# A change to a kernel

A Trainium2 kernel in Tile for eight cores. Each change is traced through the code before it is run; then its result is given, and at the end why.

## The inputs

From the reference program:

~~~python
kernel_name = 'mk_prb_d1_jaxref_r4_2c641e'
~~~

The reference program's inputs, by name, type and shape, before any split over the cores:

~~~text
L0_attn_x: bfloat16 [4, 2048, 256]
L0_attn_Wq: bfloat16 [256, 256]
L0_attn_bq: bfloat16 [256]
L0_attn_Wk: bfloat16 [256, 256]
L0_attn_bk: bfloat16 [256]
L0_attn_Wv: bfloat16 [256, 256]
L0_attn_bv: bfloat16 [256]
L0_ffn_g1: bfloat16 [256]
L0_ffn_Wq: bfloat16 [256, 256]
L0_ffn_Wdkv: bfloat16 [256, 128]
L0_ffn_Wuk: bfloat16 [128, 256]
L0_ffn_Wuv: bfloat16 [128, 256]
L0_ffn_Wo: bfloat16 [256, 256]
L0_ffn_g2: bfloat16 [256]
L0_ffn_gate_w: bfloat16 [256, 8]
L0_ffn_w1: bfloat16 [8, 256, 512]
L0_ffn_w2: bfloat16 [8, 512, 256]
~~~

## The kernel

This version passes the check below.

~~~python
import contextlib
import ml_dtypes
import numpy as np
import concourse.bass as bass
from concourse import mybir
from concourse.kernels.custom_comms.mesh import tile_mesh_allgather_device
BF = mybir.dt.bfloat16
FP = mybir.dt.float32
HF = mybir.dt.float16
U32 = mybir.dt.uint32
I32 = mybir.dt.int32
ET = mybir.EngineType
ACT = mybir.ActivationFunctionType
OP = mybir.AluOpType
AX = mybir.AxisListType
CEN = 67.0
def input_shard_spec():
    return {"L0_attn_x": (("core_a", "core_b"), None, None)}
def _tables():
    r = np.arange(64)
    pm = np.zeros((2, 128, 64), np.float32)
    for h in range(2):
        pm[h, :64] = r[:, None] <= r[None, :]
        pm[h, 64:] = r[:, None] <= r[None, :] - (1 - h)
    pm = pm.astype(ml_dtypes.bfloat16)
    sm = np.zeros((2, 128, 2, 2, 64), np.float32)
    n = np.arange(128)
    for h in range(2):
        for kb in range(2):
            key = 64 * kb + r
            sm[h, :, kb, 0] = key[None, :] <= n[:, None]
            sm[h, :, kb, 1] = key[None, :] <= n[:, None] - (1 - h)
    sm = ((sm - 1.0) * 30000.0).reshape(2, 128, 256).astype(np.float16)
    p = np.arange(128)
    same = p[:, None] // 16 == p[None, :] // 16
    ch = np.zeros((128, 280), np.float16)
    ch[:, 0:128] = np.eye(128)
    ch[:, 128:256] = same
    ch[:, 256:272] = p[:, None] % 16 == np.arange(16)[None, :]
    ch[:, 272:280] = p[:, None] // 16 == np.arange(8)[None, :]
    cf = np.zeros((128, 9), np.float32)
    cf[16::32, 0] = 1.0
    cf[17::32, 0] = 1.0
    cf[:, 1:9] = np.arange(8)
    return pm, sm, ch, cf
class K:
    pass
def kernel(tc, ins, outs):
    nc = tc.nc
    out = outs[0]
    x = ins["L0_attn_x"]
    pm_np, sm_np, ch_np, cf_np = _tables()
    pid = nc.partition_id()
    h = pid % 2
    oh = 1 - h
    with contextlib.ExitStack() as es:
        cst = es.enter_context(tc.sbuf_pool(name="cst", bufs=1))
        per = es.enter_context(tc.sbuf_pool(name="per", bufs=1))
        wk = es.enter_context(tc.sbuf_pool(name="wk", bufs=2))
        lp = es.enter_context(tc.sbuf_pool(name="lp", bufs=1))
        ps_s = es.enter_context(tc.psum_pool(name="ps_s", bufs=2))
        ps_a = es.enter_context(tc.psum_pool(name="ps_a", bufs=1))
        ps_m = es.enter_context(tc.psum_pool(name="ps_m", bufs=3))
        dr = es.enter_context(tc.tile_pool(name="dr", bufs=1, space=bass.MemoryType.DRAM))
        def misc(shape, dt=FP):
            return ps_m.tile(shape, dt, name="m", tag="m")
        xv = x.rearrange("o (p n two) d -> n (o p) two d", n=128, two=2)
        xr = per.tile([128, 8, 256], BF, name="xr")
        xos = {}
        def load_x(G):
            xos[G] = wk.tile([128, 2, 256], BF, name="xo", tag="xo")
            for t_, e in ((xr[:, 2 * G:2 * G + 2], h), (xos[G][:], oh)):
                nc.sync.dma_start(out=t_, in_=xv[:, 2 * G:2 * G + 2, bass.ds(e, 1), :].rearrange("n p o d -> n p (o d)"))
        load_x(0)
        ch = cst.tile([128, 280], HF, name="ch")
        nc.scalar.dma_start(out=ch[:], in_=nc.inline_tensor(ch_np, name="c_ch")[:, :])
        ident, bt, delta, tsel = ch[:, 0:128], ch[:, 128:256], ch[:, 256:272], ch[:, 272:280]
        cf = cst.tile([128, 9], FP, name="cf")
        nc.scalar.dma_start(out=cf[:], in_=nc.inline_tensor(cf_np, name="c_cf")[:, :])
        kbias, iota8 = cf[:, 0:1], cf[:, 1:9]
        g1 = cst.tile([128, 2], BF, name="g1")
        nc.scalar.dma_start(out=g1[:], in_=ins["L0_ffn_g1"].rearrange("(k p) -> p k", p=128))
        wd = cst.tile([128, 2, 128], BF, name="wd")
        nc.scalar.dma_start(out=wd[:], in_=ins["L0_ffn_Wdkv"].rearrange("(k p) d -> p k d", p=128))
        wtmp = wk.tile([128, 3, 256], BF, name="wtmp", tag="ev", bufs=1)
        wq = wtmp[:, 0:2]
        nc.scalar.dma_start(out=wq, in_=ins["L0_ffn_Wq"].rearrange("(k p) d -> p k d", p=128))
        wuk = wtmp[:, 2]
        nc.scalar.dma_start(out=wuk, in_=ins["L0_ffn_Wuk"][:, :])
        sm = cst.tile([128, 256], HF, name="sm")
        smd = nc.inline_tensor(sm_np, name="c_sm")
        nc.sync.dma_start(out=sm[:], in_=smd[bass.ds(h, 1), :, :].rearrange("o p c -> (o p) c"))
        wuv = cst.tile([128, 256], BF, name="wuv")
        nc.scalar.dma_start(out=wuv[:], in_=ins["L0_ffn_Wuv"][:, :])
        pm = cst.tile([128, 64], BF, name="pm")
        pmd = nc.inline_tensor(pm_np, name="c_pm")
        nc.sync.dma_start(out=pm[:], in_=pmd[bass.ds(h, 1), :, :].rearrange("o p c -> (o p) c"))
        load_x(1)
        aw = {}
        ab = {}
        for s in "qkv":
            aw[s] = cst.tile([128, 2, 256], BF, name="aw" + s)
            nc.sync.dma_start(out=aw[s][:], in_=ins["L0_attn_W" + s].rearrange("(k p) d -> p k d", p=128))
            ab[s] = wk.tile([128, 256], BF, name="ab" + s, tag="x2" if s != "v" else "u2")
            nc.sync.dma_start(out=ab[s][:], in_=ins["L0_attn_b" + s].rearrange("(o c) -> o c", o=1).to_broadcast([128, 256]))
        wo = cst.tile([128, 2, 256], BF, name="wo")
        nc.sync.dma_start(out=wo[:], in_=ins["L0_ffn_Wo"].rearrange("(k p) d -> p k d", p=128))
        g2 = cst.tile([128, 2], BF, name="g2")
        nc.sync.dma_start(out=g2[:], in_=ins["L0_ffn_g2"].rearrange("(k p) -> p k", p=128))
        gw = cst.tile([128, 2, 8], BF, name="gw")
        nc.sync.dma_start(out=gw[:], in_=ins["L0_ffn_gate_w"].rearrange("(k p) d -> p k d", p=128))
        w1 = cst.tile([128, 8, 2, 512], BF, name="w1")
        w2 = cst.tile([128, 8, 4, 256], BF, name="w2")
        for e in range(8):
            nc.sync.dma_start(out=w1[:, e], in_=ins["L0_ffn_w1"][e].rearrange("(k p) d -> p k d", p=128))
            nc.sync.dma_start(out=w2[:, e], in_=ins["L0_ffn_w2"][e].rearrange("(k p) d -> p k d", p=128))
        neg = cst.tile([128, 8], FP, name="neg")
        wkp = cst.tile([128, 16, 32], BF, name="wkp")
        wqp = cst.tile([128, 2, 16, 32], BF, name="wqp")
        amat = [per.tile([128, 4, 4, 32], HF, name=f"amat{i}") for i in range(2)]
        g1f = cst.tile([128, 2], FP, name="g1f")
        zero = cst.tile([128, 136], HF, name="zero")
        va = per.tile([128, 16, 16, 17], HF, name="va")
        g2f = cst.tile([128, 2], FP, name="g2f")
        btb = cst.tile([128, 128], BF, name="btb")
        tselb = cst.tile([128, 8], BF, name="tselb")
        def prep_early():
            nc.gpsimd.memset(neg[:], -0.5)
            nc.gpsimd.memset(wqp[:], 0.0)
            nc.vector.memset(wkp[:], 0.0)
            for a in amat:
                nc.vector.memset(a[:], 0.0)
                nc.vector.memset(a[:, :, :, 17:18], -CEN)
            nc.vector.memset(qz[0][:].rearrange("p a b c -> p (a b c)").bitcast(FP), 0.0)
        def prep_weights():
            nc.vector.tensor_copy(g1f[:], g1[:])
            nc.vector.tensor_copy(wkp[:, :, 0:16], wuk.rearrange("p (h d) -> p h d", d=16))
            nc.scalar.copy(wqp[:, :, :, 0:16], wq.rearrange("p k (h d) -> p k h d", d=16))
        def prep_late():
            nc.gpsimd.memset(zero[:], 0.0)
            nc.gpsimd.memset(va[:, :, :, 16:17], 1.0)
            yield
            nc.gpsimd.memset(qz[1][:].rearrange("p a b c -> p (a b c)").bitcast(FP), 0.0)
            yield
            nc.gpsimd.tensor_copy(g2f[:], g2[:])
            nc.gpsimd.tensor_copy(btb[:], bt)
            nc.gpsimd.tensor_copy(tselb[:], tsel)
            yield
        xn = per.tile([128, 8, 256], HF, name="xn")
        kT = per.tile([128, 4, 16, 128], HF, name="kT")
        qz = [per.tile([128, 4, 4, 256], HF, name=f"qz{i}") for i in range(2)]
        S = [K() for _ in range(4)]
        def evac(eng, out, in_, scale=None, bias=None):
            if eng == "a":
                if scale is None and bias is None:
                    nc.scalar.copy(out, in_)
                else:
                    nc.scalar.activation(out, in_, ACT.Identity, bias=0.0 if bias is None else bias, scale=1.0 if scale is None else scale)
            elif scale is not None:
                nc.vector.tensor_scalar(out, in_, scale, None, op0=OP.mult)
            elif bias is not None:
                nc.vector.tensor_scalar(out, in_, bias, None, op0=OP.add)
            else:
                nc.vector.tensor_copy(out, in_)
        def norm(G):
            o = S[G]
            if G in (1, 2):
                load_x(G + 1)
            xs = [xr[:, 2 * G], xr[:, 2 * G + 1], xos[G][:, 0], xos[G][:, 1]]
            mv = wk.tile([128, 4, 2], FP, name="mv", tag="mv")
            for i in range(4):
                st = wk.tile([128, 6], FP, name="st", tag="st")
                nc.vector.bn_stats(st[:], xs[i])
                nc.vector.bn_aggr(mv[:, i], st[:])
                if i % 2:
                    yield
            t = wk.tile([128, 2, 4], FP, name="t", tag="t")
            r = wk.tile([128, 2, 4], FP, name="r", tag="r")
            nb = wk.tile([128, 2, 4], FP, name="nb", tag="nb")
            nc.vector.tensor_scalar(t[:, 0], mv[:, :, 1], 1.0 + 1e-6, 1e-11, op0=OP.mult, op1=OP.add)
            nc.vector.tensor_scalar(t[:, 1], mv[:, :, 1], 1e-5, None, op0=OP.add)
            nc.gpsimd.tensor_tensor(out=r[:].rearrange("p a b -> p (a b)"), in0=t[:].rearrange("p a b -> p (a b)"), in1=neg[:], op=OP.pow)
            yield
            for a in range(2):
                nc.vector.scalar_tensor_tensor(out=nb[:, a], in0=mv[:, :, 0], scalar=-1.0, in1=r[:, a], op0=OP.mult, op1=OP.mult)
            us = []
            for i in range(4):
                u = wk.tile([128, 256], HF, name="u", tag="u", bufs=4)
                eng = nc.gpsimd if (G or i == 3) else nc.vector
                eng.tensor_scalar(u[:], xs[i], r[:, 0, i:i + 1], nb[:, 0, i:i + 1], op0=OP.mult, op1=OP.add)
                us.append(u)
            for p in range(2):
                nc.gpsimd.tensor_scalar(xn[:, 2 * G + p], xr[:, 2 * G + p, :], r[:, 1, p:p + 1], nb[:, 1, p:p + 1], op0=OP.mult, op1=OP.add)
            yield
            yield
            pt = misc([128, 2, 4, 128], HF)
            for i in range(4):
                for k in range(2):
                    nc.tensor.transpose(pt[:, k, i, :], us[i][:, 128 * k:128 * k + 128], ident)
            o.hT = wk.tile([128, 2, 512], HF, name="hT", tag="hT", bufs=1)
            for k in range(2):
                evac("da"[k], o.hT[:, k], pt[:, k].rearrange("p a b -> p (a b)"), scale=g1f[:, k:k + 1])
            yield
        def setup(G):
            hT = S[G].hT
            cT = wk.tile([128, 4, 2, 64], HF, name="cT", tag="cT", bufs=1)
            qT = wk.tile([128, 4, 256], HF, name="qT", tag="qT", bufs=1)
            pc = misc([128, 512])
            for k in range(2):
                nc.tensor.matmul(pc[:], lhsT=wd[:, k, :], rhs=hT[:, k], start=(k == 0), stop=(k == 1))
            evac("d", cT[:].rearrange("p a o c -> p o a c"), pc[:].rearrange("p (o a c) -> p o a c", o=2, c=64))
            for g2_ in range(2):
                pq = misc([128, 2, 256])
                for gg in range(2):
                    g = 2 * g2_ + gg
                    for k in range(2):
                        nc.tensor.matmul(pq[:, gg], lhsT=wqp[:, k, 4 * g:4 * g + 4, :].rearrange("p a c -> p (a c)"), rhs=hT[:, k, 0:256], start=(k == 0), stop=(k == 1))
                evac("ad"[g2_], qT[:, 2 * g2_:2 * g2_ + 2, :], pq[:], scale=0.25)
                yield
            for g in range(4):
                pk = misc([128, 512])
                nc.tensor.matmul(pk[:], lhsT=wkp[:, 4 * g:4 * g + 4, :].rearrange("p a c -> p (a c)"), rhs=cT[:].rearrange("p a o c -> p (a o c)"), start=True, stop=True)
                evac("ad"[g % 2], kT[:, g, 4 * G:4 * G + 4, :].rearrange("p a c -> p (a c)"), pk[:], bias=kbias)
                yield
            def sample(p, j):
                a = amat[p % 2]
                ss = ps_s.tile([128, 4, 128], FP, name="s", tag="s") if G == 0 else misc([128, 4, 128])
                if p == 0:
                    nc.tensor.matmul(ss[:], lhsT=ident, rhs=sm[:, None, 0:128].to_broadcast([128, 4, 128]), start=True, stop=False, skip_group_check=True)
                for g in range(4):
                    nc.tensor.matmul(ss[:, g], lhsT=qT[32 * j:32 * j + 18, g, 128 * (p % 2):128 * (p % 2) + 128], rhs=kT[32 * j:32 * j + 18, g, 0, :], start=(p != 0), stop=True, skip_group_check=True)
                nc.vector.tensor_reduce(out=a[:, :, j, 16], in_=ss[:], axis=AX.X, op=OP.max, negate=True)
            def augment(p):
                pa = misc([128, 4, 128])
                for g in range(4):
                    nc.tensor.matmul(pa[:, g, :], lhsT=amat[p % 2][:, g].rearrange("p a c -> p (a c)"), rhs=ident, start=True, stop=True)
                qp = qT[:, :, 128 * (p % 2):128 * (p % 2) + 128]
                nc.vector.tensor_tensor(qp, qp, pa[:], op=OP.add)
                if G == 0:
                    for j in range(4):
                        e = (nc.scalar.copy, nc.scalar.copy, nc.gpsimd.tensor_copy, nc.gpsimd.tensor_copy)[j] if p == 0 else (nc.vector.tensor_copy, nc.scalar.copy, nc.vector.tensor_copy, nc.vector.tensor_copy)[j]
                        e(qz[0][32 * j:32 * j + 32, j, :, 128 * p:128 * p + 128], qT[32 * j:32 * j + 32, :, 128 * p:128 * p + 128])
            def value(k2):
                pv = misc([128, 2, 256])
                for kk in range(2):
                    nc.tensor.matmul(pv[:, kk], lhsT=cT[:, 2 * k2 + kk].rearrange("p o c -> p (o c)"), rhs=wuv[:], start=True, stop=True)
                kb = 4 * G + 2 * k2
                evac("a", va[:, kb:kb + 2, :, 0:16], pv[:].rearrange("p k (h d) -> p k h d", d=16))
            for j in range(4):
                sample(2 * G, j)
                yield
            for j in range(4):
                sample(2 * G + 1, j)
                if j == 1:
                    augment(2 * G)
                yield
            value(0)
            yield
            value(1)
            yield
            augment(2 * G + 1)
            S[G].qT = qT
            yield
        def publish(G):
            for j in range(4):
                nc.sync.dma_start(out=qz[G % 2][32 * j:32 * j + 32, j], in_=S[G].qT[32 * j:32 * j + 32])
            yield
        rl = per.tile([128, 4, 4, 8], FP, name="rl")
        atts = {}
        pend = []
        accs = {}
        def scores(G, s, ti, last, parts):
            ncol = sum(c for _, _, c in parts)
            ss = ps_s.tile([128, 2, 2, 256], FP, name="s", tag="s")
            pp = wk.tile([128, 2, 2, 256], BF, name="pp", tag="pp", bufs=4)
            o = 0
            for kb, q0, c in parts:
                for b in range(2):
                    w = slice(64 * b, 64 * b + 64) if G == 3 else slice(0, 128)
                    nc.tensor.matmul(ss[:, b, :, o:o + c], lhsT=kT[w, s, kb, :], rhs=qz[G % 2][w, 2 * b:2 * b + 2, s, q0:256], start=True, stop=True, skip_group_check=True)
                o += c
            nc.scalar.activation(pp[:, :, :, :ncol], ss[:, :, :, :ncol], ACT.Exp)
            o = 0
            for kb, q0, c in parts:
                if kb >= 4 * G:
                    nc.gpsimd.tensor_tensor(out=pp[:, :, :, o:o + 64].rearrange("p a b c -> p (a b) c"), in0=pp[:, :, :, o:o + 64].rearrange("p a b c -> p (a b) c"), in1=pm[:, None, :].to_broadcast([128, 4, 64]), op=OP.mult)
                o += c
            return pp
        def values(G, s, ti, last, parts, pp):
            if ti == 0:
                acc = ps_a.tile([128, 2, 2, 2, 17], FP, name="acc", tag="acc")
                accs[0] = acc
                nc.tensor.matmul(acc[:].rearrange("p a b c d -> p (a b c d)"), lhsT=ident, rhs=zero[:], start=True, stop=False, skip_group_check=True)
            acc = accs[0]
            o = 0
            for kb, q0, c in parts:
                q = q0
                while q < 256:
                    qe = (q // 128 + 1) * 128
                    m = qe - q
                    for b in range(2):
                        for jj in range(2):
                            nc.tensor.matmul(acc[128 - m:128, q // 128, b, jj, :], lhsT=pp[:, b, jj, o + q - q0:o + qe - q0], rhs=va[:, kb, 4 * s + 2 * b + jj, :], start=False, stop=last, skip_group_check=True)
                    q = qe
                o += c
            if last:
                att = atts[G]
                rv = rl[:, G, s, :].rearrange("p (x j) -> p x j", x=2)
                av = acc[:].rearrange("p x b j d -> p x (b j) d")
                nc.vector.reciprocal(rv, av[:, :, :, 16])
                nc.vector.tensor_tensor(att[:, :, 64 * s:64 * s + 64].rearrange("p x (j d) -> p x j d", j=4), av[:, :, :, 0:16], rv.unsqueeze(3).to_broadcast([128, 2, 4, 16]), op=OP.mult)
        def flush(n):
            while len(pend) > n:
                values(*pend.pop(0))
        flags = {}
        def check(G):
            ok = wk.tile([128, 32], FP, name="ok", tag="ok")
            nc.vector.tensor_scalar(ok[:], rl[:, G].rearrange("p a b -> p (a b)"), 1e-33, None, op0=OP.is_ge)
            flags[G] = wk.tile([128, 1], HF, name="mn", tag="mn")
            nc.vector.tensor_reduce(out=flags[G][:], in_=ok[:], axis=AX.X, op=OP.min)
        def count(G):
            cnt = misc([1, 1])
            nc.tensor.matmul(cnt[:], lhsT=flags[G][:], rhs=va[:, 0, 0, 16:17], start=True, stop=True)
            flags[G] = wk.tile([1, 1], I32, name="ci", tag="ci")
            nc.vector.tensor_copy(flags[G][:], cnt[:])
        def guard(G, after=None):
            v = nc.values_load(flags[G][0:1, 0:1], min_val=0, max_val=128)
            with tc.If(v < 128):
                redo(G)
                if after is not None:
                    after()
        def redo(G):
            z = qz[G % 2]
            fam = wk.tile([128, 4, 4, 32], HF, name="fam", tag="yo", bufs=1)
            nc.vector.memset(fam[:], 0.0)
            madd = wk.tile([128, 448], HF, name="madd", tag="md")
            nc.vector.memset(madd[:, 0:192], -30000.0)
            nc.vector.tensor_scalar(madd[:, 192:256], pm[:], -1.0, 30000.0, op0=OP.add, op1=OP.mult)
            nc.vector.memset(madd[:, 256:448], 0.0)
            def peaks(a):
                q0 = 128 * a
                def peak(g, kb, diag):
                    ss = misc([128, 4, 128])
                    if diag is not None:
                        nc.tensor.matmul(ss[:], lhsT=ident, rhs=sm[:, None, 128 * diag:128 * diag + 128].to_broadcast([128, 4, 128]), start=True, stop=False, skip_group_check=True)
                    for j in range(4):
                        nc.tensor.matmul(ss[:, j], lhsT=z[:, j, bass.ds(g, 1), bass.ds(q0, 128)].rearrange("p o q -> p (o q)"), rhs=kT[:, bass.ds(g, 1), bass.ds(kb, 1), :].rearrange("p o r k -> p (o r k)"), start=diag is None, stop=True, skip_group_check=True)
                    rm = wk.tile([128, 4], FP, name="rm", tag="rm")
                    nc.vector.tensor_reduce(out=rm[:], in_=ss[:], axis=AX.X, op=OP.max, negate=True)
                    f = fam[:, bass.ds(g, 1), :, 16].rearrange("p o j -> p (o j)")
                    if diag == 0:
                        nc.vector.tensor_copy(f, rm[:])
                    else:
                        nc.vector.tensor_tensor(f, f, rm[:], op=OP.min)
                with tc.For_i(0, 4) as g:
                    peak(g, 2 * a + 4 * G, 0)
                    peak(g, 2 * a + 4 * G + 1, 1)
                    if G or a:
                        with tc.For_i(0, 2 * a + 4 * G) as kb:
                            peak(g, kb, None)
                pa = misc([128, 4, 128])
                for g in range(4):
                    nc.tensor.matmul(pa[:, g, :], lhsT=fam[:, g].rearrange("p a c -> p (a c)"), rhs=ident, start=True, stop=True)
                for j in range(4):
                    w = slice(32 * j, 32 * j + 32)
                    zz = z[w, j, :, bass.ds(q0, 128)]
                    nc.vector.tensor_tensor(zz, zz, pa[w], op=OP.add)
            if G:
                with tc.For_i(0, 2) as a:
                    peaks(a)
            else:
                peaks(0)
                peaks(1)
            with tc.For_i(0, 4) as s:
                acc = misc([128, 2, 2, 2, 17])
                nc.tensor.matmul(acc[:].rearrange("p a b c d -> p (a b c d)"), lhsT=ident, rhs=zero[:], start=True, stop=False, skip_group_check=True)
                def unit(kb, mask):
                    ss = ps_s.tile([128, 2, 2, 256], FP, name="s", tag="s")
                    pp = wk.tile([128, 2, 2, 256], BF, name="pp", tag="ev", bufs=1)
                    for b in range(2):
                        nc.tensor.matmul(ss[:, b], lhsT=kT[:, bass.ds(s, 1), bass.ds(kb, 1), :].rearrange("p o r k -> p (o r k)"), rhs=z[:, 2 * b:2 * b + 2, bass.ds(s, 1), :].rearrange("p b o q -> p b (o q)"), start=True, stop=mask is None, skip_group_check=True)
                        if mask is not None:
                            nc.tensor.matmul(ss[:, b], lhsT=ident, rhs=mask[:, None, :].to_broadcast([128, 2, 256]), start=False, stop=True, skip_group_check=True)
                    nc.scalar.activation(pp[:], ss[:], ACT.Exp)
                    for x_ in range(2):
                        for b in range(2):
                            for jj in range(2):
                                nc.tensor.matmul(acc[:, x_, b, jj, :], lhsT=pp[:, b, jj, 128 * x_:128 * x_ + 128], rhs=va[:, bass.ds(kb, 1), bass.ds(4 * s + 2 * b + jj, 1), :].rearrange("p o r d -> p (o r d)"), start=False, stop=False, skip_group_check=True)
                if G:
                    with tc.For_i(0, 4 * G) as kb:
                        unit(kb, None)
                with tc.For_i(0, 4) as i:
                    unit(i + 4 * G, madd[:, bass.ds(192 - 64 * i, 256)])
                rv = wk.tile([128, 2, 4], FP, name="rv", tag="rv")
                av = acc[:].rearrange("p x b j d -> p x (b j) d")
                nc.vector.reciprocal(rv[:], av[:, :, :, 16])
                nc.vector.tensor_tensor(atts[G][:, :, bass.ds(64 * s, 64)].rearrange("p x (j d) -> p x j d", j=4), av[:, :, :, 0:16], rv[:].unsqueeze(3).to_broadcast([128, 2, 4, 16]), op=OP.mult)
        def mla_units(G):
            units = [[(kb, 0, 256)] for kb in range(4 * G)]
            return units + [[(4 * G, 0, 256)], [(4 * G + 1, 64, 192), (4 * G + 3, 192, 64)], [(4 * G + 2, 128, 128)]]
        def mla(G):
            atts[G] = wk.tile([128, 2, 256], HF, name="att", tag="att", bufs=3)
            units = mla_units(G)
            for s in range(4):
                for ti, parts in enumerate(units):
                    a = (G, s, ti, ti == len(units) - 1, parts)
                    if len(pend) == 2 and pend[0][2] > 0 and all(kb < 4 * pend[0][0] for kb, _, _ in pend[0][4]):
                        flush(1)
                    pend.append(a + (scores(*a),))
                    if G and s == 0 and ti == 2:
                        check(G - 1)
                    if G and s == 0 and ti == 4:
                        count(G - 1)
                    if G and s == 0 and ti == 6:
                        guard(G - 1)
                    yield
                    flush(2)
                    yield
        l0 = per.tile([128, 8, 256], HF, name="l0")
        L = K()
        L.q8 = [lp.tile([128, 32, 16], HF, name=f"q8{i}") for i in range(2)]
        L.k8 = [lp.tile([128, 32, 16], HF, name=f"k8{i}") for i in range(2)]
        L.bds = [{s: lp.tile([128, 32, 8, 16], HF, name=f"bd{s}{i}") for s in "qkv"} for i in range(2)]
        L.dd = {s: dr.tile([1024, 256], HF, name="d" + s) for s in "qkv"}
        L.src = {s: L.dd[s][:].rearrange("g (a b) -> a g b", b=16) for s in "qkv"}
        L.R = lp.tile([128, 16, 128], HF, name="R")
        def l0_clear():
            for i in range(2):
                for s in "qkv":
                    for t in range(0, 32, 8):
                        nc.gpsimd.memset(L.bds[i][s][:, t:t + 8].rearrange("p a b c -> p (a b c)").bitcast(FP), 0.0)
                        yield
        def l0_proj(G):
            xnT = wk.tile([128, 2, 256], HF, name="xnT", tag="xnT", bufs=1)
            pt = misc([128, 2, 2, 128], HF)
            for ii in range(2):
                for k in range(2):
                    nc.tensor.transpose(pt[:, k, ii, :], xn[:, 2 * G + ii, 128 * k:128 * k + 128], ident)
            evac("a", xnT[:], pt[:].rearrange("p k a b -> p k (a b)"))
            yield
            yield
            for i, s in enumerate("qkv"):
                sb = wk.tile([128, 2, 256], HF, name="sb", tag="sb")
                pq = misc([128, 2, 256])
                w = "p (i d) -> p d i" if s != "v" else "p (d i) -> p d i"
                for m in range(2):
                    for k in range(2):
                        nc.tensor.matmul(pq[:, m], lhsT=xnT[:, k, 128 * m:128 * m + 128], rhs=aw[s][:, k, :].rearrange(w, d=16), start=(k == 0), stop=(k == 1))
                nc.vector.tensor_tensor(sb[:].rearrange("p m (d i) -> p m d i", d=16), pq[:].rearrange("p m (d i) -> p m d i", d=16), ab[s][:].rearrange(w, d=16).unsqueeze(1).to_broadcast([128, 2, 16, 16]), op=OP.add)
                nc.sync.dma_start(out=L.dd[s][256 * G:256 * G + 256, :].rearrange("(m p) c -> p m c", p=128), in_=sb[:])
                yield
        def l0_fetch(qt):
            for t in range(8):
                for s in "qkv":
                    src = L.src[s][:, 128 * t + 32 * qt:128 * t + 32 * qt + 32, :]
                    nc.sync.dma_start(out=L.bds[qt % 2][s][16 * t:16 * t + 16, :, t, :], in_=src)
                    if s != "v":
                        nc.sync.dma_start(out=(L.q8 if s == "q" else L.k8)[qt % 2][16 * t:16 * t + 16], in_=src)
        Q = [K() for _ in range(4)]
        def sweep(qt, o, s, r, **kw):
            for gi in range(32):
                nc.tensor.matmul(o[:, gi, :], lhsT=L.bds[qt % 2][s][:, gi].rearrange("p a b -> p (a b)"), rhs=r(gi), stop=True, skip_group_check=True, **kw)
                if gi % 8 == 7:
                    yield
        def l0_max(qt):
            s8 = misc([128, 32, 16])
            yield from sweep(qt, s8, "q", lambda gi: L.k8[qt % 2][:, gi, :], start=True)
            nm = wk.tile([128, 32], FP, name="nm", tag="nm")
            nc.vector.tensor_reduce(out=nm[:], in_=s8[:], axis=AX.X, op=OP.max, negate=True)
            Q[qt].md = wk.tile([128, 32, 16], HF, name="md", tag="md")
            nc.vector.tensor_tensor(Q[qt].md[:], nm[:].unsqueeze(2).to_broadcast([128, 32, 16]), delta[:, None, :].to_broadcast([128, 32, 16]), op=OP.mult)
            yield
        def l0_exp(qt):
            st8 = misc([128, 32, 16])
            nc.tensor.matmul(st8[:].rearrange("p a b -> p (a b)"), lhsT=bt, rhs=Q[qt].md[:].rearrange("p a b -> p (a b)"), start=True, stop=False, skip_group_check=True)
            yield from sweep(qt, st8, "k", lambda gi: L.q8[qt % 2][:, gi, :], start=False)
            Q[qt].pt8 = wk.tile([128, 32, 16], BF, name="pt8", tag="pt8")
            nc.scalar.activation(Q[qt].pt8[:], st8[:], ACT.Exp, scale=0.25)
            yield
        def l0_out(qt):
            pt8 = Q[qt].pt8
            o8 = misc([128, 32, 16])
            yield from sweep(qt, o8, "v", lambda gi: pt8[:, gi, :], start=True)
            nc.vector.tensor_copy(L.R[:, :, 32 * qt:32 * qt + 32].rearrange("p i g -> p g i"), o8[:])
            if qt % 2 == 0:
                L.dn = wk.tile([8, 16, 64], HF, name="dn", tag="hT", bufs=1)
            dn = misc([8, 512])
            nc.tensor.matmul(dn[:], lhsT=tselb[:], rhs=pt8[:].rearrange("p a b -> p (a b)"), start=True, stop=True)
            o = 32 * (qt % 2)
            nc.scalar.copy(L.dn[:, :, o:o + 32].rearrange("p i g -> p g i"), dn[:].rearrange("p (g i) -> p g i", i=16))
            yield
        def l0_recip(qt):
            h0 = 32 * (qt - 1)
            pd = misc([128, 16, 8], HF)
            for i in range(16):
                nc.tensor.transpose(pd[h0:h0 + 64, i, :], L.dn[:, i, :], ident[0:8, 0:8])
            nc.vector.reciprocal(rd[h0:h0 + 64], pd[h0:h0 + 64])
            yield
        rd = per.tile([128, 16, 8], FP, name="rd")
        def l0_finish():
            for hh in range(2):
                pt = misc([128, 8, 128], HF)
                for i in range(8):
                    nc.tensor.transpose(pt[:, i, :], L.R[:, 8 * hh + i, :], ident)
                for i in range(8):
                    ii = 8 * hh + i
                    nc.vector.tensor_tensor(l0[:, :, 16 * ii:16 * ii + 16], pt[:, i, :].rearrange("p (t d) -> p t d", d=16), rd[:, ii, :].unsqueeze(2).to_broadcast([128, 8, 16]), op=OP.mult)
                    if i % 2:
                        yield
        ow = out.rearrange("b (p n two) d -> b n p (two d)", n=128, two=2)
        ov = out.rearrange("b (p n two) d -> b n two p d", n=128, two=2)
        def moe_tiles(G, bbs):
            T = K()
            n = len(bbs)
            T.G, T.bbs, T.n = G, bbs, n
            T.tT = wk.tile([128, 2, n, 128], HF, name="tT", tag="tT")
            T.ya = wk.tile([128, n, 256], FP, name="ya", tag="ya")
            T.comb = wk.tile([128, n, 8], FP, name="comb", tag="comb")
            return T
        def front(T):
            G, bbs, n = T.G, T.bbs, T.n
            att = atts[G]
            aTs, x2s, u2s = [], [], []
            for i, bb in enumerate(bbs):
                pt = misc([128, 2, 128], HF)
                for k in range(2):
                    nc.tensor.transpose(pt[:, k, :], att[:, bb, 128 * k:128 * k + 128], ident)
                aT = wk.tile([128, 2, 128], HF, name="aT", tag="aT")
                evac("da"[i], aT[:], pt[:])
                aTs.append(aT)
            yield
            for i, bb in enumerate(bbs):
                pw = misc([128, 256])
                for k in range(2):
                    nc.tensor.matmul(pw[:], lhsT=aTs[i][:, k, :], rhs=wo[:, k, :], start=(k == 0), stop=(k == 1))
                x2 = wk.tile([128, 256], FP, name="x2", tag="x2")
                nc.vector.tensor_tensor(x2[:], pw[:], xn[:, 2 * G + bb], op=OP.add)
                x2s.append(x2)
            yield
            ms = wk.tile([128, n], FP, name="ms", tag="ms")
            rq = wk.tile([128, n], FP, name="rq", tag="rq")
            mv = wk.tile([128, n, 2], FP, name="mv2", tag="mv2")
            for i in range(n):
                st = wk.tile([128, 6], FP, name="st2", tag="st2")
                nc.vector.bn_stats(st[:], x2s[i][:])
                nc.vector.bn_aggr(mv[:, i], st[:])
            nc.vector.tensor_tensor(ms[:], mv[:, :, 0], mv[:, :, 0], op=OP.mult)
            nc.vector.scalar_tensor_tensor(out=ms[:], in0=ms[:], scalar=1e-6, in1=mv[:, :, 1], op0=OP.add, op1=OP.add)
            nc.gpsimd.tensor_tensor(out=rq[:], in0=ms[:], in1=neg[:, 0:n], op=OP.pow)
            for i, bb in enumerate(bbs):
                nc.gpsimd.tensor_tensor(out=T.ya[:, i], in0=x2s[i][:], in1=xr[:, 2 * G + bb, :], op=OP.add)
            yield
            yield
            for i in range(n):
                u2 = wk.tile([128, 256], HF, name="u2", tag="u2")
                nc.vector.tensor_scalar(u2[:], x2s[i][:], rq[:, i:i + 1], None, op0=OP.mult)
                u2s.append(u2)
            yield
            pt2 = misc([128, 2, n, 128], HF)
            for i in range(n):
                for k in range(2):
                    nc.tensor.transpose(pt2[:, k, i, :], u2s[i][:, 128 * k:128 * k + 128], ident)
            for k in range(2):
                evac("ad"[k], T.tT[:, k].rearrange("p a b -> p (a b)"), pt2[:, k].rearrange("p a b -> p (a b)"), scale=g2f[:, k:k + 1])
            yield
        def route(T):
            n = T.n
            pl = misc([128, n, 8])
            for i in range(n):
                for k in range(2):
                    nc.tensor.matmul(pl[:, i], lhsT=T.tT[:, k, i], rhs=gw[:, k, :], start=(k == 0), stop=(k == 1))
            lg = wk.tile([128, n, 8], FP, name="lg", tag="lg")
            nc.vector.tensor_copy(lg[:], pl[:])
            mx = wk.tile([128, n, 8], FP, name="mx", tag="mx")
            ix = wk.tile([128, n, 8], U32, name="ix", tag="ix")
            for i in range(n):
                nc.vector.max(mx[:, i], lg[:, i])
            for i in range(n):
                nc.vector.max_index(ix[:, i], mx[:, i], lg[:, i])
            e2 = wk.tile([128, 4, n], FP, name="e2", tag="e2")
            nc.vector.tensor_tensor(e2[:, 0], mx[:, :, 1], mx[:, :, 0], op=OP.subtract)
            if n == 1:
                nc.scalar.activation(e2[:, 0], e2[:, 0], ACT.Tanh, scale=0.5)
            else:
                nc.scalar.activation(e2[:, 0], e2[:, 0], ACT.Exp)
            ixf = wk.tile([128, n, 2], FP, name="ixf", tag="ixf")
            nc.vector.tensor_copy(ixf[:], ix[:, :, 0:2])
            yield
            if n == 1:
                nc.vector.tensor_scalar(e2[:, 2], e2[:, 0], -0.5, 0.5, op0=OP.mult, op1=OP.add)
                nc.vector.tensor_scalar(e2[:, 3], e2[:, 0], 0.5, 0.5, op0=OP.mult, op1=OP.add)
            else:
                nc.vector.tensor_scalar(e2[:, 1], e2[:, 0], 2.0, 2.0, op0=OP.mult, op1=OP.add)
                nc.vector.reciprocal(e2[:, 2], e2[:, 1])
                nc.vector.tensor_tensor(e2[:, 3], e2[:, 0], e2[:, 2], op=OP.mult)
            cb = wk.tile([128, n, 2, 8], FP, name="cb", tag="cb")
            for r in range(2):
                for i in range(n):
                    nc.vector.tensor_scalar(cb[:, i, r], iota8, ixf[:, i, r:r + 1], e2[:, 2 + r, i:i + 1], op0=OP.is_equal, op1=OP.mult)
            nc.vector.tensor_tensor(T.comb[:], cb[:, :, 0], cb[:, :, 1], op=OP.add)
            yield
        def experts(T):
            n = T.n
            w = 128 * n
            def down(e, hs):
                py = misc([128, n, 256])
                for i in range(n):
                    for m in range(4):
                        nc.tensor.matmul(py[:, i, :], lhsT=hs[:, m, 128 * i:128 * i + 128], rhs=w2[:, e, m, :], start=(m == 0), stop=(m == 3))
                for i in range(n):
                    nc.vector.scalar_tensor_tensor(out=T.ya[:, i], in0=py[:, i, :], scalar=T.comb[:, i, e:e + 1], in1=T.ya[:, i], op0=OP.mult, op1=OP.add)
            prev = []
            gates = route(T)
            for e in range(8):
                hs = wk.tile([128, 4, w], HF, name="hs", tag="hs" if n == 2 else "pp", bufs=2 if n == 2 else 4)
                for m0 in range(0, 4, 4 // n):
                    ph = misc([128, 4 // n, w]) if n == 2 else ps_s.tile([128, 4, w], FP, name="s", tag="s")
                    for m in range(4 // n):
                        for k in range(2):
                            nc.tensor.matmul(ph[:, m], lhsT=w1[:, e, k, 128 * (m0 + m):128 * (m0 + m) + 128], rhs=T.tT[:, k].rearrange("p a b -> p (a b)"), start=(k == 0), stop=(k == 1))
                    if n == 1:
                        nc.scalar.activation(hs[:], ph[:], ACT.Silu)
                    else:
                        th = wk.tile([128, 4 // n, w], HF, name="th", tag="th")
                        nc.scalar.activation(th[:], ph[:], ACT.Tanh, scale=0.5)
                        nc.vector.scalar_tensor_tensor(out=hs[:, m0:m0 + 4 // n, :], in0=th[:], scalar=1.0, in1=ph[:], op0=OP.add, op1=OP.mult)
                    yield
                if e < 2:
                    next(gates)
                    yield
                prev.append((e, hs))
                if len(prev) > (1 if n == 2 else 2):
                    down(*prev.pop(0))
                    yield
            while prev:
                down(*prev.pop(0))
                yield
        def gather(T):
            G, bbs, n = T.G, T.bbs, T.n
            p0 = 2 * G + bbs[0]
            yo = wk.tile([128, n, 256], BF, name="yo", tag="yo", bufs=1)
            nc.vector.tensor_tensor(yo[:], T.ya[:], l0[:, p0:p0 + n], op=OP.add)
            ev = wk.tile([128, 8, n * 256], BF, name="ev", tag="ev", bufs=1)
            tile_mesh_allgather_device(tc, ev[:], yo[:].rearrange("p a d -> p (a d)"), "R p f -> S p R f", replica_groups=[list(range(8))])
            if n == 1:
                for a in range(2):
                    eng = nc.scalar if a and bbs == (1,) else nc.sync
                    eng.dma_start(out=ow[2 * a:2 * a + 2, :, p0, :].rearrange("b n c -> n b c"), in_=ev[:, 4 * a:4 * a + 4, :].rearrange("q (b r) d -> q b (r d)", b=2))
            else:
                for r in range(8):
                    nc.sync.dma_start(out=ov[r // 2, :, r % 2, p0:p0 + n, :], in_=ev[:, r, :].rearrange("q (p d) -> q p d", d=256))
            yield
        Ts = {}
        def moe(G):
            Ts[G] = moe_tiles(G, (0, 1))
            yield from front(Ts[G])
            yield from experts(Ts[G])
        def run(*gens):
            for g in gens:
                for _ in g:
                    pass
        def chain(*gens):
            for g in gens:
                yield from g
        def drive(main, nmain, back, nback):
            done, i, live = 0, 0, True
            for _ in main:
                i += 1
                while live and done * nmain < i * nback:
                    live = next(back, 1) is None
                    done += 1
            while live:
                live = next(back, 1) is None
                done += 1
            print("steps", i, nmain, done, nback)
        def take(g, n):
            for _ in range(n):
                next(g)
                yield
        def pause(n):
            for _ in range(n):
                yield
        def l0_half(a):
            for f in (l0_max, l0_exp, l0_out):
                for qt in (a, a + 1):
                    yield from f(qt)
                    if f is l0_out and a == 0:
                        l0_fetch(qt + 2)
            yield from l0_recip(a + 1)
        def mix(a, na, b, nb):
            i = j = 0
            la = lb = True
            while la or lb:
                if la and (not lb or i * nb <= j * na):
                    la = next(a, 1) is None
                    i += 1
                else:
                    lb = next(b, 1) is None
                    j += 1
                yield
            print("mix", i, na, j, nb)
        def gathers(G):
            yield from gather(Ts[G])
        def late():
            l0_fetch(0)
            l0_fetch(1)
            yield
        with tc.manual_schedule(engines={ET.PE, ET.Activation, ET.DVE, ET.Pool}):
            prep_early()
            n0 = norm(0)
            for _ in range(3):
                next(n0)
            prep_weights()
            run(n0)
            n1 = norm(1)
            next(n1)
            run(mix(setup(0), 18, chain(take(n1, 1), prep_late(), n1), 9))
            drive(mla(0), 24, mix(chain(setup(1), publish(1), l0_proj(0), l0_proj(1)), 28, norm(2), 7), 36)
            drive(mla(1), 56, mix(chain(setup(2), publish(2), l0_proj(2), l0_proj(3), late(), setup(3)), 47, chain(norm(3), l0_clear()), 56), 79)
            drive(mla(2), 88, chain(mix(chain(pause(28), l0_half(0), pause(40), l0_half(2), l0_finish()), 139, moe(0), 32), publish(3)), 173)
            flush(0)
            drive(mla(3), 120, chain(gathers(0), moe(1), gathers(1), moe(2)), 67)
            flush(0)
            A, B = moe_tiles(3, (0,)), moe_tiles(3, (1,))
            check(3)
            count(3)
            run(front(A))
            guard(3, lambda: run(front(A)))
            run(gathers(2), mix(experts(A), 19, front(B), 7), gather(A), experts(B), gather(B))
~~~

## The check

Each version is built for the chip and then run in the instruction-level simulator with its race detector on. The run must end, and the outputs must be finite and agree with the reference within bounds. A version can fail by a data race, a semaphore race, a deadlock, NaN or inf, wrong values, a read of memory that it has not written, or a refusal by the build. The simulator fills memory that was never written with NaN and refuses most reads of bytes that still belong to an earlier tile. Tile gives a tile its slot at its first write; tiles of one tag take their slots in the order in which the code first writes them, while other ready work may be reordered; a deadlock over slots is found when the kernel is built. The race detector takes semaphore waits and drains, with what follows from them, as order. Queue order serves between TensorE's matmuls and transposes, except in the row-tile case below; on another engine it does not order a compute instruction's write after an earlier compute instruction's read, whatever the distance. It also counts as data races, when nothing orders them, two engines on one PSUM bank and 32-partition quadrant, reads included; two matmuls from different row tiles of one tiling mode into one bank and quadrant; and two Pool instructions in which different Q7 cores both read or both write the same 16 partitions, the cores being counted from each operand's start partition. A wait on an engine's compute instruction covers its earlier compute instructions. Most reads of SBUF or PSUM bytes last written under another tensor's name are refused, padding included.

## Change 1, to the kernel above

~~~diff
--- before.py
+++ after.py
@@ -275,9 +275,11 @@
             pp = wk.tile([128, 2, 2, 256], BF, name="pp", tag="pp", bufs=4)
             o = 0
             for kb, q0, c in parts:
-                for b in range(2):
-                    w = slice(64 * b, 64 * b + 64) if G == 3 else slice(0, 128)
-                    nc.tensor.matmul(ss[:, b, :, o:o + c], lhsT=kT[w, s, kb, :], rhs=qz[G % 2][w, 2 * b:2 * b + 2, s, q0:256], start=True, stop=True, skip_group_check=True)
+                for jj in range(2):
+                    for b in range(2):
+                        j = 2 * b + jj
+                        w = slice(32 * j, 32 * j + 32)
+                        nc.tensor.matmul(ss[:, b, jj, o:o + c], lhsT=kT[w, s, kb, :], rhs=qz[G % 2][w, j, s, q0:256], start=True, stop=True, skip_group_check=True)
                 o += c
             nc.scalar.activation(pp[:, :, :, :ncol], ss[:, :, :, :ncol], ACT.Exp)
             o = 0
~~~

### Trace

1. The diff has one hunk, in `scores`. The `b` loop, with `w` of 64 rows for `G == 3` and 128 otherwise, becomes a `jj`/`b` nest with `j = 2 * b + jj` and `w = slice(32 * j, 32 * j + 32)`. Each matmul now writes `ss[:, b, jj, o:o + c]` and reads `kT[w, s, kb, :]` and `qz[G % 2][w, j, s, q0:256]`. The PSUM tile `ss` (tag "s"), the tag "pp", the Exp and the masking are unchanged.

2. Shapes and legality. For part `(0, 0, 256)`, lhsT is [32, 128], rhs is [32, 256] and the output is [128, 256]. For `(4G+1, 64, 192)` rhs is [32, 192] and c = 192; its neighbour `(4G+3, 192, 64)` writes columns 192:256. Start partitions 0, 32, 64 and 96 are legal row tile positions. Both operands share the same `w`, and 256 fp32 columns fit one bank. No operand is out of bounds or refused.

3. Do the values change? In the old form all 128 rows contracted against block `j` of `qz`. Outside rows 32j..32j+31 that block is zero: both `qz` buffers are memset, and `publish` writes only `qz[G % 2][32 * j:32 * j + 32, j]`. For G = 0 the `augment` copies write the same diagonal blocks. The dropped rows therefore contributed zeros, and the product is the same. Rows 18..31 of a block come from `wqp`, whose padding is zero. The arithmetic question closes.

4. Written data. `kT` rows come from `evac(..., pk[:], bias=kbias)` over 128 partitions, and `qz` diagonal rows come as in step 3. Each is a subset of what was read before, under the same tile names, so no new unwritten read appears. `ss` columns 0..ncol are covered for all four (b, jj), as the Exp reads them.

5. Banks of `ss`. The shape [128, 2, 2, 256] FP is 4096 bytes per partition, two banks. Index `b` strides 512 floats, 2048 bytes, so `b` selects the bank and `jj` a half of it. Every output spans all 128 partitions, hence all four quadrants.

6. First trip by hand, G = 0, s = 0, part `(0, 0, 256)`:
 - jj 0, b 0: j = 0, rows 0..31, bank 0, columns 0..255.
 - jj 0, b 1: j = 2, rows 64..95, bank 1, columns 0..255.
 - jj 1, b 0: j = 1, rows 32..63, bank 0, columns 256..511.
 - jj 1, b 1: j = 3, rows 96..127, bank 1, columns 256..511.
 Thus bank 0 is written by row tiles 0 and 32, and bank 1 by row tiles 64 and 96, all in one 32-row tiling mode.

7. Is anything ordering j = 0 before j = 1? Only one matmul stands between them, itself on another row tile. No semaphore wait or drain on another engine's work falls between them: the Exp comes after all four. The Trainium skill (PSUM) states that different row tiles cannot access one PSUM bank at the same time, and that software must synchronise them; it measured a collision error or silently wrong sums. The check excepts row tiles from queue order and counts this pair as a data race. Disjoint columns do not help, since the unit is bank and quadrant.

8. Does the old code show the same pattern? For `G == 3` it used row tiles 0 and 64 with `b`, one bank each, so no bank was shared. For other G the contraction used the whole array. In `sample`, all four `g` use one `j`, so one row tile writes the bank; the p == 0 mask matmul has 128 rows, another tiling mode. Successive samples take fresh slots, and reuse follows the DVE reduce. The new sharing is introduced by the hunk.

9. A middle trip, G = 1, unit `[(5, 64, 192), (7, 192, 64)]`: eight matmuls, with bank 0 hit in the order j = 0, 1, 0, 1 and bank 1 in the order 2, 3, 2, 3. The last trip, G = 3, s = 3, part `(14, 128, 128)`, repeats step 6 with c = 128. The conflict occurs in every call of `scores`.

10. Other effects. Each start clears the written bits of its bank, but no later matmul accumulates there, and data stays. Slot order and pool sizes are untouched, so no deadlock arises.

11. Weighing: values, shapes and space hold. The pair of row tiles in one bank is unordered on every schedule, first met in `mla(0)`. The forecast is a data race through a PSUM bank conflict.

Verdict before the run: it fails with a data race (chance of passing: 4 in 100).

### Result

The version failed with a data race.

~~~text
concourse.bass_interp.WorkerRaceCondition: Worker process crashed during simulation: 1 (exit code 1), 2 (exit code 1), 3 (exit code 1), 4 (exit code 1), 5 (exit code 1), 6 (exit code 1), 7 (exit code 1), 8 (exit code 1)
Worker 1 raised bass_rust.PsumBankConflict: PSUM bank conflict (core 0): PE WRITE(s_435) and the earlier PE WRITE(s_435) both use PSUM bank 0, partitions 0-31, and nothing orders them: the earlier instruction is PE instruction #158 and engine PE is only synchronized with PE instructions through #156. PSUM collision: two Tensor Engine matmuls from different row tiles (stationary operands at SBUF partitions 0 and 32, tiling mode 32x128) write the same PSUM bank quadrant (partitions 0-127 and 0-127) without ordering. The PE array runs different row tiles of one tiling mode concurrently; on trn2 t [cut]
Prior Instruction I-437 :  PE Matmult wait:S[DVE_88]>=52 out=[dt.float32@s_435_set:[[1024, 128], [1, 256]]] in=[dt.float16@qz0_197_set:[[4096, 32], [1, 256]], dt.float16@kT_196_set:[[8192, 32], [1, 128]]] start_tensor_calc=True stop_tensor_calc=True tile_size=(32, 128) tile_position=(0, 0) ldweights=False  update:S[PE_88]++1 layer=timed_kernel
Current Instruction I-439 :  PE Matmult wait:S[Activation_88]>=11 out=[dt.float32@s_435_set+256:[[1024, 128], [1, 256]]] in=[dt.float16@qz0_197_set+132096:[[4096, 32], [1, 256]], dt.float16@kT_196_set+262144:[[8192, 32], [1, 128]]] start_tensor_calc=True stop_tensor_calc=True tile_size=(32, 128) tile_position=(32, 0) ldweights=False  update:S[PE_88]++1 layer=timed_kernel
Prior Instruction Traceback:
File "kernel.py", line 720, in kernel
drive(mla(0), 24, mix(chain(setup(1), publish(1), l0_proj(0), l0_proj(1)), 28, norm(2), 7), 36)
File "kernel.py", line 669, in drive
for _ in main:
File "kernel.py", line 411, in mla
pend.appe
~~~

## Trying a fix

Steps 6 and 7 found it: I-437 is j = 0 (tile position 0), I-439 is j = 1 (position 32, offset +256), both in bank 0 of s_435; PE instruction #158 is unordered because synchronization reaches only #156. Each bank needs one row tile until its reader finishes.

~~~diff
--- before.py
+++ after.py
@@ -272,15 +272,15 @@
         def scores(G, s, ti, last, parts):
             ncol = sum(c for _, _, c in parts)
-            ss = ps_s.tile([128, 2, 2, 256], FP, name="s", tag="s")
             pp = wk.tile([128, 2, 2, 256], BF, name="pp", tag="pp", bufs=4)
-            o = 0
-            for kb, q0, c in parts:
-                for jj in range(2):
+            for jj in range(2):
+                ss = ps_s.tile([128, 2, 512], FP, name="s", tag="s")
+                o = 0
+                for kb, q0, c in parts:
                     for b in range(2):
                         j = 2 * b + jj
                         w = slice(32 * j, 32 * j + 32)
-                        nc.tensor.matmul(ss[:, b, jj, o:o + c], lhsT=kT[w, s, kb, :], rhs=qz[G % 2][w, j, s, q0:256], start=True, stop=True, skip_group_check=True)
-                o += c
-            nc.scalar.activation(pp[:, :, :, :ncol], ss[:, :, :, :ncol], ACT.Exp)
+                        nc.tensor.matmul(ss[:, b, o:o + c], lhsT=kT[w, s, kb, :], rhs=qz[G % 2][w, j, s, q0:256], start=True, stop=True, skip_group_check=True)
+                    o += c
+                nc.scalar.activation(pp[:, :, jj, :ncol], ss[:, :, :ncol], ACT.Exp)
             o = 0
             for kb, q0, c in parts:
~~~

Each jj takes its own two-bank slot, bank b holding only j = 2 * b + jj; a slot is rewritten only after its Exp. Both parts of a unit keep one row tile per bank. PSUM stays at 4 + 1 + 3 = 8 banks. The new risk is two slots and two Exp calls per unit, but every slot is released by its own Exp before reuse, so no deadlock follows. The two Exp outputs fill pp exactly. Chance of passing: 88 in 100.

The patched version passed the check.

The pass shows that the race is gone and that the 32-row contractions keep the outputs within bounds; the patched version was not run on a chip. The patch cures the fault and keeps the four row tiles. Its price is that each unit now takes two slots and two Exp calls. "Each bank needs one row tile until its reader finishes" is stricter than the rule: a second row tile may write the bank once something orders it after the first tile's matmul. "fill pp exactly" is false: with `ncol` = 128, only half of the last axis is written.

## Why change 1 failed

The rule comes from the message and the PSUM page of the Trainium skill: different row tiles of one tiling mode may not write one bank and quadrant unordered, and separate columns do not help. Before the change, `G == 3` gave each bank one row tile through `b`, and other `G` used full-height operands. A chip would be harmed: the skill measured error 1004 from four fp32 columns per matmul upward, and these have at least 64.

The trace in hindsight. The forecast was right. Step 7 decided it, on the bank map of steps 5 and 6.

Step 7 is false in "No semaphore wait or drain on another engine's work falls between them": the second matmul itself waits on Activation. That wait does not cover the first matmul, so the finding stands.

Step 3 is false in "In the old form all 128 rows contracted": for `G == 3` the old slice held 64 rows, as step 1 had said.

The first result confirms "first met in `mla(0)`" through its traceback. It could not test the values of step 3, since the run stopped at the race. The patched version keeps the 32-row slices and passed, which agrees with step 3's conclusion.

To carry over. When a matmul's contraction is split into row tiles, list for each PSUM bank and quadrant which row tiles write it. Two different row tiles of one tiling mode in one bank and quadrant need an order that covers the earlier matmul; a wait on some other work does not supply it by itself.
